# A change to a kernel

A Trainium2 kernel in raw Bass. Each change is traced through the code before it is run; then its result is given, and at the end why.

## The inputs

From the reference program:

~~~python
kernel_name = 'mk_conv_attn_hybrid_d4_conv_nhwc768_r4_341aa6'
~~~

The reference program's inputs, by name, type and shape:

~~~text
x: float32 [8, 16, 16, 192]
L0_conv_norm1_w: float32 [192]
L0_conv_norm1_b: float32 [192]
L0_conv_qkv_w: float32 [192, 576]
L0_conv_qkv_b: float32 [576]
L0_conv_proj_w: float32 [192, 192]
L0_conv_proj_b: float32 [192]
L0_conv_rel_pos_h: float32 [27, 16]
L0_conv_rel_pos_w: float32 [27, 16]
L0_conv_norm2_w: float32 [192]
L0_conv_norm2_b: float32 [192]
L0_conv_fc1_w: float32 [192, 768]
L0_conv_fc1_b: float32 [768]
L0_conv_fc2_w: float32 [768, 192]
L0_conv_fc2_b: float32 [192]
L1_conv_w1: float32 [2, 8, 24, 24]
L1_conv_w2: float32 [2, 8, 24, 24]
L1_conv_b1: float32 [2, 8, 24]
L1_conv_b2: float32 [2, 8, 24]
L2_attn_Wqkv: float32 [192, 576]
L2_attn_bqkv: float32 [576]
L2_attn_Wo: float32 [192, 192]
L2_attn_bo: float32 [192]
L2_attn_Wconv: float32 [12, 1, 33, 1]
L2_ffn_router_w: float32 [8, 192]
L2_ffn_w1: float32 [8, 512, 192]
L2_ffn_w2: float32 [8, 192, 512]
L3_attn_w_qkv: float32 [192, 576]
L3_attn_w_proj: float32 [192, 192]
L3_ffn_router_w: float32 [192, 8]
L3_ffn_w1: float32 [8, 192, 768]
L3_ffn_b1: float32 [8, 768]
L3_ffn_w2: float32 [8, 768, 192]
L3_ffn_b2: float32 [8, 192]
~~~

## The kernel

This version passes the check below. Parts that the changes do not touch are left out, as marked.

~~~python
import math
from contextlib import ExitStack, contextmanager
import concourse.bass as bass
from concourse import mybir
F32 = mybir.dt.float32
BF16 = mybir.dt.bfloat16
F16 = mybir.dt.float16
I32 = mybir.dt.int32
U32 = mybir.dt.uint32
ALU = mybir.AluOpType
ACT = mybir.ActivationFunctionType
AX = mybir.AxisListType
B, HH, WW, C = 8, 16, 16, 192
T = HH * WW
P = 128
NT = B * T // P
TI = T // P
NH, HD = 12, 16
CH = C // 2
HB = CH // HD
WS = 14
W0 = WS * WS
WQ = W0 // 2
EXT = T - W0
PADS = W0 - 4
EK = EXT + PADS
EKT = EK // 2
REL = 2 * WS
SR = 96
FF = 768
MF = FF // P
Q_TERM = (0, 0, 0, 1, 1, 2)
K_TERM = (0, 1, 2, 0, 1, 0)
def free(ap, *dims):
    return bass.AP(tensor=ap.tensor, offset=ap.offset, ap=[list(ap.ap[0])] + [list(d) for d in dims])
def rows(ap, offset, *dims):
    return bass.AP(tensor=ap.tensor, offset=offset, ap=[list(d) for d in dims])
def wait_all(eng, steady, *waits):
    values = [value if isinstance(value, int) else eng.to_reg(value) for _, value in waits]
    eng.wait_ge(waits[0][0], 1)
    eng.wait_ge(steady, 1)
    for (sem, _), value in zip(waits, values):
        eng.wait_ge(sem, value)
EARLY = 2 * FF + MF * C + C + 16
class Stage:
    def __init__(self, nc, name):
        self.nc, self.name, self.ctx, self.used = nc, name, ExitStack(), []
    def __enter__(self):
        self.ctx.__enter__()
        return self
    def __exit__(self, *e):
        left = self.ctx.__exit__(*e)
        numbers = sorted(self.used)
        first = 0
        for k in range(1, len(numbers) + 1):
            if k == len(numbers) or numbers[k] != numbers[k - 1] + 1:
                self.nc.gpsimd.sem_clear(range(numbers[first], numbers[k - 1] + 1))
                first = k
        return left
    def sb(self, name, shape, dt=F32):
        return self.ctx.enter_context(self.nc.sbuf_tensor(f"{self.name}_{name}", shape, dt))
    def ps(self, name, shape=(P, 512), dt=F32):
        return self.ctx.enter_context(self.nc.psum_tensor(f"{self.name}_{name}", list(shape), dt))
    def sem(self, name):
        sem = self.ctx.enter_context(self.nc.semaphore(f"{self.name}_{name}"))
        self.used.append(sem.num)
        return sem
# ... lines 68 to 74 stand in the diff
        n = math.prod(dims)
        names = "abc"[:len(dims)]
        tiles[name] = buf[0:prt, at:at + n].rearrange(f"p ({' '.join(names)}) -> p {' '.join(names)}", **dict(zip(names, dims)))
        at += n
    return tiles
class Early:
    def __init__(self, st, transfers):
        self.transfers = transfers
        self.early_in, = st.sems("early_in")
    def start(self, sp):
        for dst, src in self.transfers:
            sp.dma_start(dst, src, allow_slow_non_contiguous=True).then_inc(self.early_in, 16)
    def finish(self, sp):
        sp.wait_ge(self.early_in, 16 * len(self.transfers))
class LnStats:
    def __init__(self, st, G, eps):
        self.nc, self.G, self.eps = st.nc, G, eps
        self.part = st.sb("stat_part", [P, 2, TI, 6])
        self.ve = st.sb("stat_ve", [P, 2, TI])
        self.exponent = st.sb("stat_exponent", [P, TI])
        self.parts_done, self.mv_done, self.pow_done, self.kept = st.sems("stat_parts stat_mv stat_pow stat_kept")
    def init(self, pool):
        pool.sem_inc(self.kept, 2)
        self.nc.gpsimd.memset(self.exponent[:, :], -0.5).then_inc(self.pow_done, 1)
    def vector(self, nc, dve, i, u, *ready):
        for sem, value in ready:
            dve.wait_ge(sem, value)
        dve.wait_ge(self.kept, i + 1)
        for t in range(TI):
            nc.vector.bn_stats(self.part[:, u, t, :], self.G["X"][:, TI * i + t, :]).then_inc(self.parts_done, 1)
        dve.wait_ge(self.parts_done, TI * (i + 1))
        for t in range(TI):
            nc.vector.bn_aggr(self.G["MV"][:, TI * i + t, :], self.part[:, u, t, :]).then_inc(self.mv_done, 1)
    def gpsimd(self, nc, pool, i, u):
        pool.wait_ge(self.mv_done, TI * (i + 1))
        nc.gpsimd.tensor_scalar(self.ve[:, u, :], self.G["MV"][:, TI * i:TI * (i + 1), 1], self.eps, None, ALU.add).then_inc(self.pow_done, 1)
        pool.wait_ge(self.pow_done, i + 2)
        nc.gpsimd.tensor_tensor(self.G["RSTD"][:, TI * i:TI * (i + 1)], self.ve[:, u, :], self.exponent[:, :], ALU.pow).then_inc(self.kept, 1)
class Normed:
    def __init__(self, st, G, weights=None):
        self.st, self.G, self.weights = st, G, weights
        self.xn = st.sb("xn", [P, 2, TI, C])
        self.both = st.sb("xT", [CH, 2, 2 * T])
        self.xT = [self.both[:, :, u * T:(u + 1) * T] for u in range(2)]
        self.psT = [st.ps(f"psT{u}") for u in range(2)]
        self.normed, self.turned, self.xT_done, self.xT_free = st.sems("xn_done xn_turned xT_done xT_free")
    def vector(self, nc, dve, i, u):
        dve.wait_ge(self.turned, i + 1)
        for t in range(TI):
            k = TI * i + t
            nc.vector.tensor_scalar(self.xn[:, u, t, :], self.G["X"][:, bass.ds(k, 1), :].rearrange("p a c -> p (a c)"),
                                    self.G["MEAN"][:, bass.ds(k, 1)], self.G["RSTD"][:, bass.ds(k, 1)],
                                    ALU.subtract, ALU.mult).then_inc(self.normed, 1)
    def tensor(self, nc, pe, i, u):
        pe.wait_ge(self.normed, TI * (i + 1))
        pe.wait_ge(self.xT_done, i + 1)
        ps = self.psT[u][0:CH, :].rearrange("p (k n) -> p k n", k=2)
        for t in range(TI):
            for k in range(2):
                mm = nc.tensor.transpose(ps[:, k, t * P:(t + 1) * P], self.xn[:, u, t, k * CH:(k + 1) * CH], self.G["ident"][:, :])
        mm.then_inc(self.turned, 1)
    def scalar(self, nc, act, i, u):
        act.wait_ge(self.turned, i + 3)
        act.wait_ge(self.xT_free, i + 1)
        ps = self.psT[u][0:CH, :].rearrange("p (k n) -> p k n", k=2)
        if self.weights is None:
            nc.scalar.activation(self.xT[u][:, :, :], ps, ACT.Copy).then_inc(self.xT_done, 1)
        else:
            w, b = self.weights
            nc.scalar.activation(self.xT[u][:, 0, :], ps[:, 0, :], ACT.Identity, bias=b[:, 0:1], scale=w[:, 0:1])
            nc.scalar.activation(self.xT[u][:, 1, :], ps[:, 1, :], ACT.Identity, bias=b[:, 1:2], scale=w[:, 1:2]).then_inc(self.xT_done, 1)
    def init_credit(self, eng):
        eng.sem_inc(self.turned, 2)
        eng.sem_inc(self.xT_done, 2)
        eng.sem_inc(self.xT_free, 2)
@contextmanager
def images(eng):
    with eng.Fori(0, B // 2) as pair:
        yield pair * 2
def ahead(eng, first, rest):
# ... lines 155 to 163 left out
class Pieces:
    def __init__(self, st, G, name, prt, dims, n=2, dmas=1, rests=()):
        self.G, self.n, self.unit = G, n, 16 * dmas
# ... lines 167 to 169 left out
        self.out = [st.sem(f"{name}_out{u}") for u in range(n)]
# ... lines 171 to 206 left out
def opening(nc, G, x, w, w_conv, consts):
    with Stage(nc, "l0q") as st:
# ... lines 209 to 224 left out
        loaded = [st.sem(f"loaded{i}") for i in range(B)]
# ... lines 226 to 229 left out
        full, emptied = [st.sem(f"full{c}") for c in range(5)], [st.sem(f"emptied{c}") for c in range(5)]
        rounds = [(2 * a + axis, a, axis) for a in range(2) for axis in range(2)]
        block = st.block()
# ... lines 233 to 488 left out
def full_attention(nc, G, stats_eps):
    with Stage(nc, "l3a") as st:
# ... lines 491 to 510 left out
        stack_in, rows_in = [st.sem(f"stack_in{k}") for k in range(ring)], [st.sem(f"rows_in{k}") for k in range(ring)]
# ... lines 512 to 514 left out
        block = st.block()
# ... lines 516 to 567 left out
        def _(pe):
# ... lines 569 to 591 left out
            def score_t(n, s):
# ... lines 593 to 595 left out
                if u == 0 and s == 0:
                    pe.wait_ge(rows_in[k % ring], 16 * (k // ring + 1))
# ... lines 598 to 659 left out
        def _(act):
# ... lines 661 to 667 left out
            def copy_max(k):
                act.wait_ge(m_turned, k + 1)
                if k >= 2:
                    act.wait_ge(rows_in[(k - 2) % ring], 16 * ((k - 2) // ring + 1))
                nc.scalar.activation(M[k % 2][:, :], psA[0:MROW * GQ, :], ACT.Copy).then_inc(m_copied, 1)
            def max_rows(k):
                act.wait_ge(m_copied, k + 1)
                act.dma_start(QS[k % ring][SR:QR, :, :], M[k % 2][:, :]).then_inc(rows_in[k % ring], 16)
# ... lines 676 to 738 left out
def term_rows(sp, dst, src, at, terms, sem):
    for t, piece in enumerate(terms):
        sp.dma_start(dst[t * HD:(t + 1) * HD, :, :], rows(src, at + piece * C * 2 * T, [2 * T, HD], [HD * 2 * T, GQ], [1, 2 * T])).then_inc(sem, 16)
def window_attention(nc, G, w_out, stats_eps, transfers):
    with Stage(nc, "l0a") as st:
# ... lines 744 to 764 left out
        stack_in, rows_in = [st.sem(f"stack_in{k}") for k in range(ring)], [st.sem(f"rows_in{k}") for k in range(ring)]
# ... lines 766 to 769 left out
        early = Early(st, transfers)
        block = st.block()
# ... lines 772 to 831 left out
        def _(pe):
# ... lines 833 to 871 left out
            def score_t(n, s):
# ... lines 873 to 876 left out
                if j == 0 and s == 0:
                    pe.wait_ge(rows_in[k % ring], 16 * (k // ring + 1))
# ... lines 879 to 960 left out
        def _(act):
# ... lines 962 to 975 left out
            def copy_max(k):
                act.wait_ge(m_turned, k + 1)
                if k >= 2:
                    act.wait_ge(rows_in[(k - 2) % ring], 16 * ((k - 2) // ring + 1))
                nc.scalar.activation(M[k % 2][:, :], psA[0:MROW * GQ, :], ACT.Copy).then_inc(m_copied, 1)
            def max_rows(k):
                act.wait_ge(m_copied, k + 1)
                act.dma_start(QS[k % ring][SR:QR, :, :], M[k % 2][:, :]).then_inc(rows_in[k % ring], 16)
# ... lines 984 to 1054 left out
def l0_mlp(nc, G, w):
    with Stage(nc, "l0m") as st:
# ... lines 1057 to 1065 left out
        xw_out, permuted, x_in = st.sems("xw_out permuted x_in")
        xw, xr = G["xw"], G["xr"]
        block = st.block()
        @block.sync
        def _(sp):
            for p in range(NP - 1):
# ... lines 1072 to 1079 left out
                sp.dma_start(X, rows(xr, p * W2 * C, [C, P], [P * C, 4], [1, C])).then_inc(x_in, 16)
            sp.wait_ge(x_in, 16 * (NP - 1))
# ... lines 1082 to 1170 left out
def l1_afno(nc, G, w, consts, transfers):
    with Stage(nc, "l1") as st:
# ... lines 1173 to 1193 left out
        early = Early(st, transfers)
        xw_out, permuted, x_in = st.sems("xw_out permuted x_in")
        block = st.block()
# ... lines 1197 to 1199 left out
        def _(sp):
# ... lines 1201 to 1217 left out
            sp.dma_start(X, rows(G["xr"], n0 * C, [C, P], [P * C, 2 * TI], [1, C])).then_inc(x_in, 16)
# ... lines 1219 to 1364 left out
        def _(dve):
# ... lines 1366 to 1371 left out
            def total(p):
                if p == NP - 1:
                    dve.wait_ge(x_in, 16)
# ... lines 1375 to 1477 left out
def l2_features(nc, G, w, consts, transfers):
    with Stage(nc, "l2p") as st:
# ... lines 1480 to 1497 left out
        early = Early(st, transfers)
        block = st.block()
# ... lines 1500 to 1517 left out
        def _(pe):
# ... lines 1519 to 1529 left out
            def project(i, between):
# ... lines 1531 to 1539 left out
                between()
# ... lines 1541 to 1745 left out
        block = st.block()
# ... lines 1747 to 1856 left out
def route_transfers(G, w_router, transposed, constants_too):
    t, consts = G["marks"], G["consts"]
    out = [(t["RW"][:, k, :], rows(w_router, k * CH, [1, CH], [C, E]) if transposed else w_router[k * CH:(k + 1) * CH, :]) for k in range(2)]
    if constants_too:
        out += [(t[name], consts[name]) for name in ("ones", "desc", "tiles_at", "before", "steps")]
        out += [(G[name][:, :], consts[name]) for name in ("tri", "onesb", "earlier", "count", "token")]
    return out
def route(nc, G, name, top, side):
    with Stage(nc, name) as st:
# ... lines 1866 to 1869 left out
        D = 2
# ... lines 1871 to 1875 left out
        RW, ones, desc, tiles_at, before, steps_of = (G["marks"][n] for n in ("RW", "ones", "desc", "tiles_at", "before", "steps"))
# ... lines 1877 to 1901 left out
        block = st.block()
# ... lines 1903 to 2073 left out
            dve.wait_ge(exp_done, 1)
            link(V.tensor_reduce(den[:, :], Z[:], AX.X, ALU.add))
            if top == 1:
                V.reciprocal(top_p[:, :], den[:, :]).then_inc(top_done, 1)
                link(V.tensor_scalar(m[:, :], m[:, :], -float(CAP), float(CAP * E - 1), ALU.mult, ALU.add))
            ranks = psP[:, 0:NT * E].rearrange("p (t e) -> p t e", t=NT)
            dve.wait_ge(pre_mm, 1)
            if top == 2:
                link(V.tensor_tensor(over[:], free(psP[:, NT * E:NT * E + 1], [1, E], [0, NT]), free(steps_of[:, 0:1], [0, E], [1, NT]), ALU.is_gt))
                link(V.tensor_reduce(tl[:, :], over[:], AX.X, ALU.add))
                link(V.tensor_tensor(chosen[:], free(tl[:, 0:1], [0, E], [1, E]), before[:, :, :], ALU.mult))
                V.tensor_reduce(base[:, :], chosen[:], AX.X, ALU.add).then_inc(base_done, 1)
                dve.wait_ge(base_done, 1)
                link(V.tensor_tensor(RK[:], ranks, over_t(base), ALU.add))
                for k in range(2):
                    link(V.tensor_tensor((W, EQ)[k][:], RK[:], M[k][:], ALU.mult))
                    link(V.tensor_reduce(S[:, k, :], (W, EQ)[k][:], AX.X, ALU.add))
                link(V.tensor_scalar(SI[:], S[:], -1.0, None, ALU.add))
            else:
                dve.wait_ge(picked, 1)
                link(V.tensor_tensor(W[:], ranks, MT[:], ALU.mult))
                link(V.tensor_reduce(S[:, 0, :], W[:], AX.X, ALU.add))
                V.tensor_scalar(drop[:, :], S[:, 0, :], float(CAP), 2.0 * B * T, ALU.is_ge, ALU.mult)
                link(V.tensor_tensor(best[:, :], S[:, 0, :], m[:, :], ALU.add))
                link(V.tensor_tensor(SI[:, 0, :], best[:, :], drop[:, :], ALU.add))
            link(V.tensor_scalar(HI[:], SI[:], 7, None, ALU.arith_shift_right))
            link(V.tensor_scalar(LO[:], SI[:], P - 1, None, ALU.bitwise_and))
            n = top * NT
            V.tensor_tensor(OH[:], free(count[:, 0:1], [0, n], [1, TILES]), free(HI[:, 0, 0:1], [1, n], [0, TILES]), ALU.is_equal).then_inc(hot_done, 1)
            for k in range(top):
                V.tensor_tensor(OL[k][:], free(count[:, 0:1], [0, NT], [1, P]), free(LO[:, k, 0:1], [1, NT], [0, P]), ALU.is_equal).then_inc(low_done, 1)
                if k == 0:
                    if top == 2:
                        link(V.reciprocal(den[:, :], den[:, :]))
                        V.tensor_tensor(Pb[:], Z[:], over_e(den), ALU.mult).then_inc(probs, 1)
                    dve.wait_ge(hot_done, 1)
                    if top == 2:
                        V.tensor_tensor(OHT[:].rearrange("p (k t) n -> p k t n", k=top), OH[:].rearrange("p (k t) n -> p k t n", k=top), free(token[:, 0:1], [NT, top], [1, NT], [0, TILES]), ALU.mult).then_inc(hot_done, 1)
                    else:
                        dve.wait_ge(pieces_done, 1)
                        V.tensor_tensor(OHT[:].rearrange("p t (w n) -> p t w n", w=WAYS), free(OH[:, 0, 0:1], [TILES, NT], [0, WAYS], [1, TILES]), free(TG[:, 0, 0:1], [WAYS, NT], [1, WAYS], [0, TILES]), ALU.mult).then_inc(hot_done, 1)
            if top == 2:
                dve.wait_ge(imp_mm, 1)
                link(V.tensor_reduce(G["imp"][:, :], psI[:, 0:NT * E].rearrange("p (t e) -> p e t", t=NT), AX.X, ALU.add))
            dve.wait_ge(tab_mm, 1)
            tab = psTab[:, 0:TILES]
            if top == 2:
                V.tensor_copy(G["tab"][:, :], tab).then_inc(slots_done, 1)
                link(V.tensor_scalar(te[:, :], tab, 0.0, -1.0 - B * T, ALU.is_gt, ALU.mult))
                link(V.tensor_tensor(te[:, :], tab, te[:, :], ALU.add))
                V.tensor_scalar(G["token_at"][:, :], te[:, :], float(B * T), float(B * T - 1), ALU.add, ALU.min).then_inc(slots_done, 1)
            else:
                V.tensor_scalar(G["token_at"][:, 0:TILES], tab, float(B * T), float(B * T - 1), ALU.add, ALU.min).then_inc(slots_done, 1)
                V.tensor_scalar(G["result_at"][:, :], psTab[:, 0:TILES], float(B * T), None, ALU.add).then_inc(slots_done, 1)
                part = [psTab[:, w * TILES:(w + 1) * TILES] for w in range(WAYS)]
                link(V.tensor_copy(GR[:, :], part[2]))
                link(V.scalar_tensor_tensor(GR[:, :], part[3], 1 / PIECE, GR[:, :], ALU.mult, ALU.add))
                link(V.tensor_scalar(GR[:, :], GR[:, :], 1 / PIECE, None, ALU.mult))
                V.tensor_tensor(G["gate_at"][:, :], part[1], GR[:, :], ALU.add).then_inc(slots_done, 1)
class ExpertWeights:
    def __init__(self, nc, G, w1t, w2t):
        self.nc, self.G, self.w1t, self.w2t = nc, G, w1t, w2t
    def __call__(self, st):
        self.w_in, = st.sems("w_in")
        return self
    def sync(self, sp):
        half = E * FI // 2
        for j in range(2):
            for p0, count, k, c0 in SPLIT:
                sp.dma_start(self.G["W1T"][p0:p0 + count, k, j * half:(j + 1) * half], rows(self.w1t, c0 * E * FI + j * half, [E * FI, count], [1, half])).then_inc(self.w_in, 16)
            m = E * FI // P // 2
            sp.dma_start(self.G["W2T"][:, j * m:(j + 1) * m, :], rows(self.w2t, j * half * C, [C, P], [P * C, m], [1, C])).then_inc(self.w_in, 16)
        sp.wait_ge(self.w_in, 16 * 8)
RING = 4
def slots_of_pairs(eng, slot):
    pairs = SLOT_TILES // 2
    for s in range(-3, 0):
        slot(0, s, lambda ahead: s + ahead >= 0)
    with eng.Fori(0, pairs // RING - 1) as q:
        for s in range(RING):
            slot(q, s, lambda ahead: True)
    for s in range(RING):
        slot(pairs // RING - 1, s, lambda ahead: s + ahead < RING)
def experts_any(nc, G, transfers, rows_out):
    with Stage(nc, "l2e") as st:
        NM, PAIRS = FI // P, SLOT_TILES // 2
        X = [st.sb(f"X{r}", [P, 2, C]) for r in range(RING)]
        XT = [st.sb(f"XT{b}", [P, 3, P]) for b in range(2)]
        H = [[st.sb(f"H{b}{t}", [P, FI]) for t in range(2)] for b in range(2)]
        W1R = [st.sb(f"W1R{b}", [P, FI]) for b in range(2)]
        HT = [[st.sb(f"HT{b}{t}", [P, NM, P]) for t in range(2)] for b in range(2)]
        Y = [st.sb(f"Y{r}", [P, 2, C]) for r in range(RING)]
        psX, psY = st.ps("psX"), st.ps("psY")
        psH = [[st.ps(f"psH{b}{t}") for t in range(2)] for b in range(2)]
        psT = [st.ps(f"psT{t}") for t in range(2)]
        x_in = [st.sem(f"x_in{r}") for r in range(RING)]
        y_out = rows_out
        xt_mm, xt_done, w_done, h_mm, h_done, ht_mm, ht_done, y_mm, y_done, y_free = st.sems("xt_mm xt_done w_done h_mm h_done ht_mm ht_done y_mm y_done y_free")
        Pb, *M = G["choice"]
        imp, bal, tab, late, empty = G["imp"], st.sb("bal", [P, E]), G["tab"], st.sb("late", [P, SLOT_TILES]), st.sb("empty", [P, SLOT_TILES])
        W, gk, den = st.sb("W", [P, NT, E]), [st.sb(f"gk{k}", [P, NT]) for k in range(2)], st.sb("den", [P, NT])
        chain, placed = st.sems("chain placed")
        early = Early(st, transfers)
        block = st.block()
        W1T, W2T = G["W1T"], G["W2T"]
        halves = (slice(0, HALF), slice(HALF, P))
        def expert_of(eng, j):
            return eng.value_load(G["tile_expert"][0:1, bass.ds(j, 1)], min_val=0, max_val=E - 1)
        @block.sync
        def _(sp):
            early.start(sp)
            early.finish(sp)
        @block.gpsimd
        def _(pool):
            at = lambda table, k: bass.IndirectOffsetOnAxis(ap=table[:, k:k + 1], axis=0)
            def fetch(p):
                pool.wait_ge(xt_mm, p + 1)
                for t in range(2):
                    pool.indirect_dma_start(out=X[p % RING][:, t, :], out_offset=None, in_=G["xn"], in_offset=at(G["token_at"], 2 * p + t)).then_inc(x_in[p % RING], 16)
            def put(p):
                pool.wait_ge(y_done, p + 3)
                for t in range(2):
                    pool.indirect_dma_start(out=G["ys"], out_offset=at(G["result_of"], 2 * p + t), in_=Y[p % RING][:, t, :], in_offset=None,
                                            bounds_check=2 * B * T - 1, oob_is_err=False).then_inc(y_out[p % RING], 16)
            pool.sem_inc(y_free, RING)
            for p in range(RING):
                fetch(p)
            pool.wait_ge(placed, 1)
            for p in range(PAIRS):
                if p + RING < PAIRS:
                    fetch(p + RING)
                put(p)
                if 2 <= p < PAIRS - 2:
                    pool.wait_ge(y_out[(p - 2) % RING], 32 * ((p - 2) // RING + 1))
                    pool.sem_inc(y_free, 1)
        @block.tensor
        def _(pe):
            for sem, k in ((xt_mm, RING), (xt_done, 1), (h_mm, 4), (h_done, 4), (ht_mm, 4), (ht_done, 2), (y_mm, 2), (y_done, 2)):
                pe.sem_inc(sem, k)
            def turn_tokens(q, s):
                p = q * RING + s
                pe.wait_ge(x_in[s % RING], (q + s // RING) * 32 + 32)
                pe.wait_ge(xt_done, p + 1)
                for t in range(2):
                    nc.tensor.transpose(psX[:, t * P:(t + 1) * P], X[s % RING][:, t, 0:P], G["ident"][:, :])
                nc.tensor.transpose(psX[halves[0], 2 * P:3 * P], X[s % RING][:, 0, P:], G["ident"][:, :])
                mm = nc.tensor.matmul(psX[halves[1], 2 * P:3 * P], X[s % RING][:, 1, P:], G["ident"][:, :], start=True, stop=True)
                mm.then_inc(xt_mm, 1)
            def first_layer(q, s):
                p, b = q * RING + s, s % 2
                experts = [expert_of(pe, p * 2 + t) for t in range(2)]
                pe.wait_ge(xt_done, p + 2)
                pe.wait_ge(h_done, p * 2 + 2)
                for t, e in enumerate(experts):
                    nc.tensor.matmul(psH[b][t][:, :], XT[b][:, t, :], W1T[:, 0, bass.ds(e * FI, FI)], start=True, stop=False)
                pe.wait_ge(w_done, p + 1)
                for t in range(2):
                    nc.tensor.matmul(psH[b][t][:, :], XT[b][halves[t], 2, :], W1R[b][halves[t], :], start=False, stop=True).then_inc(h_mm, 1)
            def turn_hidden(q, s):
                p, b = q * RING + s, s % 2
                for t in range(2):
                    pe.wait_ge(h_done, p * 2 + t + 5)
                    pe.wait_ge(ht_done, p * 2 + t + 1)
                    for mb in range(NM):
                        mm = nc.tensor.transpose(psT[t][:, mb * P:(mb + 1) * P], H[b][t][:, mb * P:(mb + 1) * P], G["ident"][:, :])
                    mm.then_inc(ht_mm, 1)
            def second_layer(q, s):
                p, b = q * RING + s, s % 2
                experts = [expert_of(pe, p * 2 + t) for t in range(2)]
                pe.wait_ge(y_done, p + 2)
                for t, e in enumerate(experts):
                    pe.wait_ge(ht_done, p * 2 + t + 3)
                    for mb in range(NM):
                        mm = nc.tensor.matmul(psY[:, t * C:(t + 1) * C], HT[b][t][:, mb, :],
                                              W2T[:, bass.ds(e * NM + mb, 1), :].rearrange("p a c -> p (a c)"), start=(mb == 0), stop=(mb == NM - 1))
                mm.then_inc(y_mm, 1)
            def slot(q, s, has):
                for ahead, step in ((1, turn_hidden), (2, first_layer), (0, second_layer), (3, turn_tokens)):
                    if has(ahead):
                        step(q, s + ahead)
            slots_of_pairs(pe, slot)
        @block.scalar
        def _(act):
            def slot(q, s, has):
                if has(2):
                    s += 2
                    p, b = q * RING + s, s % 2
# ... lines 2261 to 2266 left out
        def _(dve):
            def turned(q, s):
                p, b = q * RING + s, s % 2
                dve.wait_ge(xt_mm, p + RING + 1)
# ... lines 2271 to 2276 left out
            def hidden_of(q, s):
                p, b = q * RING + s, s % 2
# ... lines 2279 to 2282 left out
            def result_of(q, s):
                p, b = q * RING + s, s % 2
                dve.wait_ge(y_mm, p + 3)
                dve.wait_ge(y_free, p + 1)
                nc.vector.tensor_copy(Y[s % RING][:, :, :], psY[:, 0:2 * C].rearrange("p (t c) -> p t c", t=2)).then_inc(y_done, 1)
# ... lines 2288 to 2322 left out
class AllExperts:
    def __init__(self, nc, ctx, G, w1, w2, out):
        self.G, self.w1, self.w2, self.out = G, w1, w2, out
        self.st = ctx.enter_context(Stage(nc, "l3w"))
        self.A = [self.st.sb(f"A{e}", [P, 2 * FF + MF]) for e in range(E)]
        self.B = [self.st.sb(f"B{e}", [P, MF * C + C]) for e in range(E)]
        self.a_in = [self.st.sem(f"a_in{e}") for e in range(E)]
        self.b_in = [self.st.sem(f"b_in{e}") for e in range(E)]
# ... lines 2331 to 2347 left out
def experts_each(nc, G, weights, out):
    with Stage(nc, "l3e") as st:
        two = lambda name, shape: [st.sb(f"{name}{b}", shape) for b in range(2)]
        D = 4
# ... lines 2352 to 2357 left out
        x_in, r_out = [st.sem(f"x_in{k}") for k in range(D)], st.sems("r_out0 r_out1")
        xt_mm, xt_done, h_mm, h_done, y_mm, z_done, y_done, r_done = st.sems("xt_mm xt_done h_mm h_done y_mm z_done y_done r_done")
        H3 = MF // 2
        block = st.block()
# ... lines 2362 to 2370 left out
        def _(pool):
            at = lambda table, k: bass.IndirectOffsetOnAxis(ap=table[:, k:k + 1], axis=0)
            def fetch(e):
                if e >= D:
                    pool.wait_ge(r_done, TC * (e - D + 1))
                for t in range(TC):
                    pool.indirect_dma_start(out=X[e % D][:, t, :], out_offset=None, in_=G["xn"], in_offset=at(G["token_at"], TC * e + t)).then_inc(x_in[e % D], 16)
# ... lines 2378 to 2394 left out
        def _(pe):
            def turn(e):
                b = e % 2
                pe.wait_ge(x_in[e % D], (e // D + 1) * 16 * TC)
# ... lines 2399 to 2499 left out
def combined_inputs(nc, G, eps, rows_out):
    with Stage(nc, "l3p") as st:
# ... lines 2502 to 2508 left out
        y_in = [st.sem(f"y_in{i}") for i in range(B)]
        added, pads_done, q_mm, q_free, k_mm, k_free, v_free = st.sems("added pads_done q_mm q_free k_mm k_free v_free")
        block = st.block()
        @block.sync
        def _(sp):
            for sem in rows_out:
                sp.wait_ge(sem, 32 * (SLOT_TILES // 2 // RING))
# ... lines 2516 to 2632 left out
                col = 2 * T + k // PK * PKP + k % PK
                one[r, col] = one[WS + c, col] = 1
                win[row, col] = -1e30 if r < h and c < wd else 0
        for k, e in enumerate(ext):
            rowsq[2 * (e[2] - 1) + u, W0 + u * EXT + k] = 1
    head = np.zeros((CH, HB), np.float32)
    head[np.arange(CH), np.arange(CH) // HD] = 1
    unit = np.eye(T).reshape(T, HH, WW)
    freq = np.fft.rfft2(unit, norm="ortho").reshape(T, NF)
    turned = np.roll(freq, F2, 1)
    dft = np.stack([np.concatenate([f.real, f.imag], 1).reshape(TI, P, 2 * NF) for f in (freq, turned)]).transpose(2, 0, 1, 3)
    eye = np.eye(NF).reshape(NF, HH, WF)
    inv = np.stack([np.fft.irfft2(eye * z, s=(HH, WW), norm="ortho").reshape(NF, T) for z in (1, 1j)])
    idftb = np.zeros((2, 2, F2, 2, T))
    for u in range(2):
        idftb[:, u, :, u] = inv[:, P:]
    bf = np.dtype("bfloat16")
    return {"ident": np.eye(P, dtype=np.float32), "reverse": f32(np.eye(KS)[::-1]), "headmask": head,
            "gnones": np.full((P, P), 1 / (T * GC), np.float32), "dft": f32(dft), "idft": f32(inv[:, :P].transpose(1, 0, 2)), "idftb": f32(idftb.reshape(4 * F2, 2, T)),
            "zeros": np.zeros((8 * C,), np.float32), "ones": np.ones((P, P), np.float32),
            "tri": np.triu(np.ones((P, P))).astype(bf), "onesb": np.ones((P, P)).astype(bf), "desc": np.tile(f32(E - np.arange(E)), (P, 1)),
            "earlier": np.concatenate([np.kron(np.triu(np.ones((NT, NT)), 1), np.eye(E)), np.tile(np.eye(E), (NT, 1))], 1).astype(bf),
            "steps": np.tile(f32(np.arange(NT) * P), (P, 1)), "before": np.tile(f32(np.tril(np.ones((E, E)), -1) * P), (P, 1, 1)),
            "tiles_at": np.tile(f32(np.arange(SLOT_TILES) * P), (P, 1)), "count": np.tile(np.arange(P, dtype=np.int32), (P, 1)),
            "token": np.concatenate([np.arange(NT)[None, :] * P + np.arange(P)[:, None] + n for n in (-B * T, 1)], 1).astype(np.float16), "blockones": head @ head.T,
            "koh": np.concatenate([one, one, one, win]).astype(bf), "winrows": rowsq.astype(bf)}
def window_order(x):
    import numpy as np
    images_ = x.reshape(B, T, C)
    order = [np.concatenate([(np.arange(r0, r0 + h)[:, None] * WW + np.arange(c0, c0 + wd)).ravel() for r0, c0, h, wd, _ in windows])
             for windows in (WINDOWS, WINDOWS[1:] + WINDOWS[:1])]
    return np.concatenate([images_[i][order[i % 2]] for i in range(B)])
class Network:
    def __init__(self, nc, w, consts, ctx):
        self.nc, self.w, self.consts, self.ctx, self.tail = nc, w, consts, ctx, ExitStack()
        self.G = {"consts": consts, "steady": ctx.enter_context(nc.semaphore("steady"))}
        self.sb(ctx, X=(P, NT, C), MV=(P, NT, 2), RSTD=(P, NT), ident=(P, P), early0=(P, EARLY), early1=(P, EARLY))
        for name, n, dt in (("tri", P, BF16), ("onesb", P, BF16), ("earlier", NT * E + E, BF16), ("count", P, I32), ("token", 2 * NT, F16)):
            self.G[name] = ctx.enter_context(nc.sbuf_tensor(name, [P, n], dt))
        self.G["MEAN"] = self.G["MV"][:, :, 0]
        self.dram(xw=(B * T, C), xr=(B * T, C), band=(NH, P * TW), xn=(B * T, C))
        self.dram(BF16, qd=(B, 3 * C * T), kd=(B, 3 * C * T))
    def sb(self, ctx, **shapes):
        for name, shape in shapes.items():
            self.G[name] = ctx.enter_context(self.nc.sbuf_tensor(name, list(shape), F32))
    def dram(self, dt=F32, **shapes):
        for name, shape in shapes.items():
            self.G[name] = self.nc.dram_tensor(name, list(shape), dt).ap()
    def part(self, name):
        return {k[len(name):]: v for k, v in self.w.items() if k.startswith(name)}
    def window_attention(self):
        nc, G, w = self.nc, self.G, self.part("L0_conv_")
        with ExitStack() as ctx:
            self.sb(ctx, QF=(CH, 2, B * T), VA=(WQ, 2 * B, NH, 32), VE=(2 * EXT, B // 2, NH, 32), VP=(2 * EXT, NH, 32), vb=(P, C), pb=(P, C), RT=(CH, 2, 2 * WS - 1), hm=(CH, HB))
            self.dram(BF16, kbd=(3, C), rd=(3 * REL * NH, B * T))
            G["first"] = {name: ctx.enter_context(nc.sbuf_tensor(f"first_{name}", list(shape), BF16)) for name, shape in
                          (("QS", (QR, GQ, 2 * T)), ("KS", (QR, GQ, 2 * T)), ("RS", (RM, GQ, 2 * T)), ("KOH", (RM, KC)), ("KP", (QR, NH, 2 * PKP)))}
            opening(nc, G, self.w["x"], w, self.w["L2_attn_Wconv"], self.consts)
            window_attention(nc, G, w["proj_w"], 1e-6, mlp_tiles(G, G["early0"], w) + afno_tiles(G, G["early1"], self.part("L1_conv_"), self.consts))
    def window_mlp(self):
        l0_mlp(self.nc, self.G, self.part("L0_conv_"))
    def fourier(self):
        G = self.G
        transfers = landmark_tiles(G, G["early0"], self.part("L2_attn_"), self.consts) + route_transfers(G, self.w["L2_ffn_router_w"], True, True)
        l1_afno(self.nc, G, self.part("L1_conv_"), self.consts, transfers)
    def landmark_attention(self):
        nc, G, w = self.nc, self.G, self.part("L2_attn_")
        self.routing()
        self.sb(self.tail, W1T=(P, 2, E * FI), W2T=(P, E * FI // P, C))
        with ExitStack() as ctx:
            self.sb(ctx, K1T=(CH, 2, B * T), CV=(CH, 2, B * T), K3=(CH, NG, CH), K2L=(CH, NG, LM), MB=(CH, NG, CH))
            l2_features(nc, G, w, self.consts, full_tiles(G, G["early1"], self.w["L3_attn_w_qkv"], self.w["L3_attn_w_proj"]))
            l2_inverse(nc, G, self.consts)
            route(nc, G, "l2r", 2, ExpertWeights(nc, G, self.w["w1t"], self.w["w2t"]))
    def routing(self):
        G, alloc = self.G, lambda name, n, dt: self.ctx.enter_context(self.nc.sbuf_tensor(name, [P, n], dt))
        G["gates"] = [alloc(f"gate{k}", NT, F32) for k in range(2)]
        G["tile_expert"] = alloc("tile_expert", SLOT_TILES, I32)
        G["token_at"] = alloc("token_at", SLOT_TILES, U32)
        G["result_of"] = alloc("result_of", SLOT_TILES, U32)
        G["tab"] = self.tail.enter_context(self.nc.sbuf_tensor("tab", [P, SLOT_TILES], F32))
        G["imp"] = self.tail.enter_context(self.nc.sbuf_tensor("imp", [P, E], F32))
        G["choice"] = [self.tail.enter_context(self.nc.sbuf_tensor(f"choice{k}", [P, NT, E], F32)) for k in range(3)]
    def two_experts(self, rows_out):
        nc, G, w = self.nc, self.G, self.part("L2_ffn_")
        G["ys"] = nc.dram_tensor("ys2", [2 * B * T, C], F32).ap()
        with self.tail:
            experts_any(nc, G, route_transfers(G, self.w["L3_ffn_router_w"], False, False), rows_out)
    def full_attention(self, rows_out):
        with ExitStack() as ctx:
            G = dict(self.G, VA=ctx.enter_context(self.nc.sbuf_tensor("Vall3", [P, NT, NH, 32], F32)))
            combined_inputs(self.nc, G, 1e-5, rows_out)
            full_attention(self.nc, G, 1e-5)
    def one_expert(self, out):
        nc, G = self.nc, self.G
        G["xn"] = nc.dram_tensor("xn3", [B * T, 2 * C], F32).ap()
        with ExitStack() as ctx:
            G["gate_at"] = ctx.enter_context(nc.sbuf_tensor("gate_at", [P, B * T // P], F32))
            G["result_at"] = ctx.enter_context(nc.sbuf_tensor("result_at", [P, B * T // P], U32))
            weights = AllExperts(nc, ctx, G, self.w["w13"], self.w["w23"], out)
            route(nc, G, "l3r", 1, weights)
            experts_each(nc, G, weights, out)
def build(nc, w, consts, out):
    with ExitStack() as ctx:
        net = Network(nc, w, consts, ctx)
        net.window_attention()
        net.window_mlp()
        net.fourier()
        net.landmark_attention()
        with Stage(nc, "l2y") as between:
            rows_out = [between.sem(f"rows_out{r}") for r in range(RING)]
            net.two_experts(rows_out)
            net.full_attention(rows_out)
        net.one_expert(out.rearrange("b h w c -> (b h w) c"))
def kernel(**inputs):
    import concourse.bacc as bacc
    import numpy as np
    from concourse.bass_utils import run_bass_kernel_spmd
    nc = bacc.Bacc("TRN2", target_bir_lowering=False, num_devices=1)
    arrays = {}
    def dram_input(name, a):
        arrays[name] = np.ascontiguousarray(a)
        return nc.dram_tensor(name, arrays[name].shape, mybir.dt.from_np(arrays[name].dtype), kind="ExternalInput").ap()
    w = {name: dram_input(f"in_{name}", window_order(np.asarray(a)) if name == "x" else a)
         for name, a in inputs.items() if name not in ("L2_ffn_w1", "L2_ffn_w2", "L3_ffn_w1", "L3_ffn_b1", "L3_ffn_w2", "L3_ffn_b2")}
    w["w1t"] = dram_input("in_w1t", np.transpose(np.asarray(inputs["L2_ffn_w1"]), (2, 0, 1)).reshape(C, E * FI))
    w["w2t"] = dram_input("in_w2t", np.transpose(np.asarray(inputs["L2_ffn_w2"]), (0, 2, 1)).reshape(E * FI, C))
    w1, b1, w2, b2 = (np.asarray(inputs[f"L3_ffn_{n}"]) for n in ("w1", "b1", "w2", "b2"))
    w["w13"] = dram_input("in_w13", np.concatenate([w1[:, :P], np.tile(w1[:, P:], (1, 2, 1)), b1.reshape(E, MF, P).transpose(0, 2, 1)], 2))
    w["w23"] = dram_input("in_w23", np.concatenate([w2.reshape(E, MF, P, C).transpose(0, 2, 1, 3).reshape(E, P, MF * C), np.tile(b2.reshape(E, 1, C), (1, P, 1))], 2))
    consts = {name: dram_input(f"const_{name}", a) for name, a in constants().items()}
    out = nc.dram_tensor("out", [B, HH, WW, C], F32, kind="ExternalOutput").ap()
    build(nc, w, consts, out)
    return run_bass_kernel_spmd(nc, [arrays], core_ids=[0]).results[0]["out"]
~~~

## The check

Each version is built for the chip and then run in the instruction-level simulator with its race detector on. The run must end, and the outputs must be finite and agree with the reference within bounds. A version can fail by a data race, a semaphore race, a deadlock, NaN or inf, wrong values, a read of memory that it has not written, or a refusal by the build. The simulator fills memory that was never written with NaN and refuses most reads of bytes that still belong to an earlier tile.

## Change 1, to the kernel above

~~~diff
--- before.py
+++ after.py
@@ -68,7 +68,7 @@
     def sems(self, names):
         return [self.sem(n) for n in names.split()]
     def block(self):
-        return self.ctx.enter_context(self.nc.Block())
+        return self.ctx.enter_context(self.nc.Block(no_gpsimd_drain=True))
 def carve(buf, **shapes):
     tiles, at = {}, 0
     for name, (prt, *dims) in shapes.items():
~~~

### Trace

1. The diff has one hunk, in `Stage.block`: `self.nc.Block()` becomes `self.nc.Block(no_gpsimd_drain=True)`. It touches every block of every stage: l0q, l0a, l0m, l1, the blocks opened by `l2_features` and `l2_inverse`, the route stages, l2e, l3p, l3a and l3e. No buffer, bank, shape, index or semaphore number changes. By its name, the argument leaves out the drain of the GPSIMD engine at the end of a block. The inner code of `Block` is not printed. The name speaks of the drain only, so the join of the engines is taken to stay.

2. What the drain could have protected. The Trainium skill's PSUM page says that a sequencer instruction waits only for earlier engine instructions to be dispatched, and that a drain waits for the engine to go idle. Without it, Pool may reach the end of a block with its last compute instruction still running. Two of the things that follow a block are `self.nc.gpsimd.sem_clear(...)` in `Stage.__exit__`, and reuse of the stage's SBUF. The question is whether some Pool instruction has an increment or a write that nobody in the block waits for.

3. `LnStats.gpsimd`. Per image Pool does the add (`pow_done`), then `pool.wait_ge(self.pow_done, i + 2)`, then the pow (`kept`).
At i=0 `pow_done` must reach 2: the memset gives 1 and the add 1. At i=3 it must reach 5, and at i=7 it must reach 9, which is all of its increments. So the memset and every add are waited for.
`kept` starts at 2 and ends at 10. The printed `dve.wait_ge(self.kept, i + 1)` reaches only 8 at i=7, so the pows of images 6 and 7 are not covered by that line.
Their output is `RSTD`, which `Normed.vector` reads for images 6 and 7 in the same pass. `Normed.vector` itself waits only on `turned`; its callers are left out. A reader on Vector needs a wait on `kept` up to 10 whatever happens at block end, because a drain at the end cannot order a read inside the block. That demand does not depend on the changed line.

4. `experts_any`, where Pool does only waits, `sem_inc` and indirect DMAs. Fetches: pair p adds 32 to `x_in[p % RING]`, and `turn_tokens` waits for `(q + s // RING) * 32 + 32`, for the first pair 32 and for the last 32·PAIRS/RING. Each fetch is therefore consumed before Tensor ends.
`y_free`: Pool gives RING=4 and then one for each p from 2 to PAIRS-3, that is PAIRS-4 more, PAIRS in all. Vector's last wait is p+1 = PAIRS. These are sequencer increments and all are waited for, so the clear after the block meets none late.

5. The stores. `put(p)` adds 32 to `y_out[p % RING]`, and Pool waits for those of p-2 up to p = PAIRS-3, that is through pair PAIRS-5. The last four pairs are in flight at block end.
Their semaphores are `rows_out`, owned by stage l2y, so the l2e clear does not touch them. The next stage opens with `sp.wait_ge(sem, 32 * (SLOT_TILES // 2 // RING))` for each, the full count of each ring slot, so `ys` is read after all stores land.

6. The Y buffers behind these four stores are released at the l2e exit and may be handed to `Vall3` or to l3p tiles. Does a write there precede the wait on `rows_out`? An engine drain waits for the engine; the Trainium skill states completion of a DMA only through its semaphore. That does not settle whether the old drain covered these reads; with it left out, ordering here has to come from the `rows_out` waits. The first writes in l3p (`pads_done`, the `exponent` memset) and the addresses are left out, so this place stays open. It is the one where the old drain could have mattered, if it also waited for the software DMA queue.

7. `experts_each` and the other DMA uses. `x_in[e % D]` is waited at `(e // D + 1) * 16 * TC` by `turn`, every expert included, and `fetch` waits on `r_done` before reusing a slot. The Pool code of route, opening and the feature stages is not printed; a result written there by Pool for a later stage without a wait inside the block would now be exposed. The printed final results of route (`token_at`, `result_at`, `gate_at`) come from Vector, which the argument does not name.

8. Deadlock: no wait or increment is removed, so every threshold counted above is still reachable. Values: no arithmetic changes. Space and operand rules are untouched.

9. Weighing. The printed Pool compute is ordered by semaphores inside its blocks, and the DMAs that outlive a block carry semaphores that outlive it too. The riskiest access is the store out of `Y` against reuse of its bytes in l3p, closed for `ys` by the `rows_out` wait and for the bytes only as far as the unseen writers follow it. If that fails, a data race comes first. The forecast is a pass, with moderate confidence.

Verdict before the run: it passes the check (chance of passing: 64 in 100).

### Result

The version failed with a semaphore race.

~~~text
SemaphoreRace: Pool (I-4622) clears semaphore 174:l0a_stat_kept from 10 to 0 but is not ordered after these increments of it, which may then land after it:
  Pool (I-1538) (incremented it to 10)
~~~

## Trying a fix

The clear of `l0a_stat_kept` in `Stage.__exit__`, I-4622 on Pool, is not ordered after I-1538 on Pool, the increment to 10. `LnStats.init` gives 2 and each of the eight pows in `LnStats.gpsimd` gives 1, so 10 is the pow of image 7. `dve.wait_ge(self.kept, i + 1)` reaches only 8, and Pool waits on `pow_done`, which covers the add but not the pow. Queue order on Pool does not complete a compute instruction before a clear by its sequencer; the drain dropped by `no_gpsimd_drain=True` did. Step 3 counted this gap but looked only at readers of `RSTD`. The repair is to make Pool wait for every pow. After pow i the count is i + 3, so a wait there covers image 7 and every stage that uses `LnStats`.

~~~diff
--- before.py
+++ after.py
@@ -111,4 +111,5 @@
         pool.wait_ge(self.pow_done, i + 2)
         nc.gpsimd.tensor_tensor(self.G["RSTD"][:, TI * i:TI * (i + 1)], self.ve[:, u, :], self.exponent[:, :], ALU.pow).then_inc(self.kept, 1)
+        pool.wait_ge(self.kept, i + 3)
 class Normed:
     def __init__(self, st, G, weights=None):
~~~

At i=7 Pool waits for 10, the full count, so both the clear and the release of `ve` and `exponent` follow the last pow. The wait needs only the initial 2 and pows already issued, so it adds no deadlock, and no space is used. The drain stays out. The main risk is a second fault of the same kind: Pool compute in left-out parts of route, `opening` or the feature stages may have increments or writes that only the drain ordered. Chance of passing: 66 in 100.

The patched version passed the check.

The pass confirms that the wait for i + 3 orders the pows of `LnStats` before the clear, and that no second fault of this kind stops the run in the check; the patched version was not run on a chip. The patch cures the fault and leaves every block undrained. Pool now also waits after the earlier images' pows, though the message names only the increment of the last one. The forecast's risk about Pool compute rests on left-out lines.

## Why change 1 failed

The deciding rule comes from the Trainium skill's PSUM page: semaphore operations run on the sequencer, which waits for dispatch of earlier engine instructions, not for their completion. Before the change the drain at the end of `Block()` stood between the last pow and the clear. A chip could be harmed: an increment landing after the clear leaves the semaphore at 1 for its next user. How often that timing occurs on a chip was not measured.

The trace in hindsight. Step 3 had the numbers: `kept` "ends at 10" and the printed wait "reaches only 8". It never set the uncovered increment against the `sem_clear`, although step 2 had asked exactly that question.

It also assumed that `Normed.vector` reads those images "in the same pass". The printed signatures point elsewhere: `window_attention` takes `stats_eps`, while `def l0_mlp(nc, G, w)` takes none, so the l0a statistics are likely read in l0m, after the block. If so, the end of step 3 is false too: for a read after the block, the demand does depend on the changed line. Step 3 is right that the printed Vector wait covers neither the pow of image 6 nor that of image 7; the first is likely ordered by Pool's own later wait on `pow_done`.

Step 9's "ordered by semaphores inside its blocks" is false for the last pow of l0a, which no wait inside the block covers. Step 6 is wrong that the `Y` reuse is "the one where the old drain could have mattered", and step 9 repeats this by calling that store the riskiest access and expecting a data race first: the drain mattered for the clear of `kept`. Step 4 did carry the right check, final value against last wait, through to the clear, but only for l2e.

The `Y` reuse left open in step 6 is still there in the patched version, where l2e stays undrained; the simulator pass does not settle it for a chip.

To carry over. When a block-end drain of an engine is removed, compare every semaphore's final value with the highest wait on it; an engine increment that those waits do not cover must still be ordered before a clear issued by the sequencer, even on the same engine. A drain, a wait for the full count, or a wait on a later instruction that completes after it does this, if it comes before the clear.
